# A change to a kernel

A Trainium2 kernel in raw Bass. Each change is traced through the code before it is run; then its result is given, and at the end why.

## The inputs

The reference program's inputs, by name, type and shape:

~~~text
x: float32 [6250, 128]
src: int32 [206250]
dst: int32 [206250]
edge_attr_128: float32 [206250, 128]
edge_attr_4: float32 [206250, 4]
edge_attr_8: float32 [206250, 8]
L0_gnn_W_l: float32 [128, 128]
L0_gnn_b_l: float32 [128]
L0_gnn_W_r: float32 [128, 128]
L0_gnn_b_r: float32 [128]
L0_gnn_W_e: float32 [128, 128]
L0_gnn_att: float32 [8, 16]
L0_gnn_b_att: float32 [128]
L0_gnn_W1: float32 [128, 512]
L0_gnn_b1: float32 [512]
L0_gnn_W2: float32 [512, 128]
L0_gnn_b2: float32 [128]
L0_gnn_g1: float32 [128]
L0_gnn_be1: float32 [128]
L0_gnn_g2: float32 [128]
L0_gnn_be2: float32 [128]
L1_gnn_W1_0e: float32 [32, 64]
L1_gnn_W1_1o: float32 [32, 64]
L1_gnn_W_mlp1: float32 [8, 64]
L1_gnn_W_mlp2: float32 [64, 64]
L1_gnn_Wp_00: float32 [64, 32]
L1_gnn_Wp_01: float32 [64, 32]
L1_gnn_Wp_10: float32 [64, 32]
L1_gnn_Wp_11: float32 [64, 32]
L1_gnn_W2_0e: float32 [64, 32]
L1_gnn_W2_1o: float32 [64, 32]
~~~

## The kernel

This version passes the check below. Parts that the changes do not touch are left out, as marked.

~~~python
import numpy as np
from contextlib import ExitStack
import concourse.bass as bass
from concourse import mybir
F32 = mybir.dt.float32
BF16 = mybir.dt.bfloat16
I32 = mybir.dt.int32
ALU = mybir.AluOpType
ACT = mybir.ActivationFunctionType
P = 128
N, E, D, H = 6250, 206250, 128, 8
O = D // H
# ... lines 13 to 15 left out
MUL, RADIAL, HID = 32, 8, 64
V3 = 3 * MUL
TG = 4
GE = TG * P
G = -(-E // GE)
T = G * TG
E_PAD = G * GE
# ... lines 23 to 27 left out
BLOCKS = BATCHES * NB + 1
# ... lines 29 to 31 left out
PEEL = G % U + U
# ... lines 33 to 41 left out
SELF_SCALE = MIX_C / float(np.sqrt(MUL))
FEAT_SCALE = 1.0 / float(np.sqrt(MUL))
CONV_SCALE = MIX_S / float(np.sqrt(2 * MUL) * np.sqrt(32.0) * np.sqrt(2.0))
CONV_SCALE_B = CONV_SCALE / float(np.sqrt(3.0))
class Step:
    def __init__(self, at, i=0, stride=U, turns=False):
        self.at, self.i, self.stride, self.turns = at, i, stride, turns
    def back(self, n):
        return Step(self.at - n, self.i, self.stride, self.turns)
    def index(self, scale=1, plus=0):
        base = self.at * scale + plus
        return self.i * (self.stride * scale) + base if self.turns else base
    def uses(self, n=1, by=1):
        base = (self.at // n + 1) * by
        return self.i * (self.stride // n * by) + base if self.turns else base
    def slot(self, n):
        return self.at % n
def at_least(eng, sem, value):
    if not isinstance(value, int) or value > 0:
        eng.wait_ge(sem, value)
# ... lines 62 to 81 left out
B = 12
SPAN = 2 * B
FIRST = G % B if G % B else B
LAST = [8, 4]
SIZES = [FIRST] + [B] * ((G - FIRST) // B - 1) + LAST
WHERE = [(s, j) for s, n in enumerate(SIZES) for j in range(n)]
STEADY = B + 7
SHORT = G - sum(LAST)
def message_steps():
    at = []
    for g, (s, j) in enumerate(WHERE):
        soonest = g - j + SIZES[s] - 1 + 8
        if s == 0:
            at.append(soonest + j)
        elif g + STEADY < SHORT:
            at.append(g + STEADY)
        else:
            at.append(max(soonest, SHORT, at[-1] + (at[-2] == at[-1])))
    return at
MESSAGE_AT = message_steps()
LOOP_FROM, AFTER_LOOP = FIRST + 2 * SPAN - 1, sum(LAST) + 1
JOBS = (G - AFTER_LOOP - LOOP_FROM) // SPAN
# ... lines 104 to 117 left out
class Ring:
    def __init__(self, nc, ctx, q):
        self.q = q
        self.idx = ctx.enter_context(nc.sbuf_tensor("ring_idx", [P, 2, B * TG], I32))
        self.rows = ctx.enter_context(nc.sbuf_tensor("ring_rows", [P, SPAN, TG, D], F32))
# ... lines 123 to 126 left out
    def load(self, eng, s, first, n):
        eng.dma_start(self.idx[:, s.slot(2), 0:n * TG], self.q["src_tiles"][:, bass.ds(first.index(TG), n * TG)]).then_inc(self.idx_loaded[s.slot(2)], 16)
    def gather(self, pool, k):
# ... lines 130 to 134 left out
        for t in range(TG):
            pool.indirect_dma_start(self.rows[:, b, t, :], None, self.q["xl"][:, :],
                                    bass.IndirectOffsetOnAxis(ap=self.idx[:, s.slot(2), j * TG + t:j * TG + t + 1], axis=0)
# ... lines 138 to 141 left out
class Ahead:
    def __init__(self, nc, ctx, sb, q, attn_acc):
        self.q = q
        self.resid = attn_acc[:, :, :, :].rearrange("p t h o -> p t (h o)")[:, :, 0:D]
        self.acc = ctx.enter_context(nc.sbuf_tensor("c_acc_conv", [P, BLOCKS, 2 * D], F32))
        self.edge4 = sb["xT"][:, 0:T * 4].rearrange("p (t c) -> p t c", c=4)
        self.idx = ctx.enter_context(nc.sbuf_tensor("ahead_idx", [P, T], I32))
        self.radial = ctx.enter_context(nc.sbuf_tensor("ahead_radial", [2 * RADIAL, 2, RADIAL_GROUPS, GE // 2], F32))
        self.rows = ctx.enter_context(nc.sbuf_tensor("ahead_rows", [P, U, TG, D], F32))
# ... lines 151 to 154 left out
    def load_edge4(self, eng):
        eng.dma_start(self.edge4, self.q["edge4_tiles"].rearrange("p (t c) -> p t c", c=4)).then_inc(self.edge4_loaded, 16)
    def load_idx(self, eng):
        eng.dma_start(self.idx[:, :], self.q["src_tiles"][:, 0:T]).then_inc(self.idx_loaded, 16)
    def load_radial(self, eng, k):
        b = k.slot(2 * RADIAL_GROUPS) // RADIAL_GROUPS
        eng.dma_start(self.radial[:, b, :, :].rearrange("p g e -> p (g e)"),
                      self.q["radial_halves"][:, bass.ds(k.index(GE // 2), RADIAL_GROUPS * (GE // 2))]).then_inc(self.radial_loaded[b], 16)
    def gather(self, pool, k):
        for t in range(TG):
            pool.indirect_dma_start(self.rows[:, k.slot(U), t, :], None, self.q["feat"][:, :],
                                    bass.IndirectOffsetOnAxis(ap=self.idx[:, bass.ds(k.index(TG, t), 1)], axis=0)
                                    ).then_inc(self.rows_gathered[k.slot(U)], 16)
def place(g):
    s, j = WHERE[g.at]
    return Step(s, g.i, SPAN // B, g.turns), j, SIZES[s]
def lines_in_slot(s):
    base = 16 * SAME_SLOT[s.at]
    return s.i * (16 * B) + base if s.turns else base
def messages(k, later, live):
    if k.turns:
        return [k.back(STEADY + later)]
    return [Step(g, 0, k.stride) for g, at in enumerate(MESSAGE_AT) if at + later == k.at]
# ... lines 178 to 182 left out
def bc(ap, axis, n):
    ap = ap.unsqueeze(axis)
    shape = list(ap.shape)
    shape[axis] = n
    return ap.broadcast_to(shape)
def set_up(nc, sb, q, out, acc, ring):
    with ExitStack() as ctx:
        def tile(name, shape, dt=F32):
            return ctx.enter_context(nc.sbuf_tensor("set_" + name, shape, dt))
# ... lines 192 to 206 left out
        last_all, same = tile("last_all", [H, T], I32), tile("same", [H, 2, G + 1])
        span, widest = tile("span", [1, G]), tile("widest", [1, 1])
# ... lines 209 to 241 left out
        with nc.Block() as block:
# ... lines 243 to 284 left out
            def _(dve):
# ... lines 286 to 294 left out
                for n in range(BATCHES):
                    dve.wait_ge(xl_projected, n + 1)
                    at_least(dve, xl_stored[n % ROW_SLOTS], n // ROW_SLOTS * 16)
                    nc.vector.tensor_tensor(rows[:, n % ROW_SLOTS, :, :], proj[:, n % 8, :].rearrange("p (t f) -> p t f", f=D), bc(sb["b_l"][:, :], 1, NB), ALU.add).then_inc(rows_ready, 1)
        with nc.Block() as block:
            @block.sync
            def _(sp):
                sp.dma_start(lines[:, :], q["dst_lines"]).then_inc(lines_loaded, 16)
                sp.dma_start(group_base[:, :], q["group_base"]).then_inc(lines_loaded, 16)
                for to, of in consts:
                    sp.dma_start(to, of).then_inc(consts_loaded, 16)
# ... lines 306 to 308 left out
                for to, of in later:
                    sp.dma_start(to, of).then_inc(ring.later_loaded, 16)
# ... lines 311 to 332 left out
            def _(act):
                for n in range(BATCHES + 1):
                    if n < BATCHES:
                        act.wait_ge(xr_projected, n + 1)
                        at_least(act, parts_stored[n % SLOTS], n // SLOTS * 16)
                        nc.scalar.activation(parts[:, n % SLOTS, :, 0, :], proj[:, n % 8, :].rearrange("p (t f) -> p t f", f=D), ACT.Copy).then_inc(high_ready, 1)
                    if n:
                        g = n - 1
                        act.wait_ge(rest_ready, g + 1)
                        nc.scalar.activation(parts[:, g % SLOTS, :, 1, :], proj[:, g % 8, :].rearrange("p (t f) -> p t f", f=D), ACT.Copy).then_inc(mid_ready, 1)
            @block.vector
            def _(dve):
# ... lines 345 to 355 left out
                dve.tensor_tensor(rel_lines[:, 0, :, :], ends, bc(group_base[:, :], 2, P), ALU.subtract).then_inc(rel_ready, 1)
# ... lines 357 to 365 left out
                dve.tensor_tensor(same[:, 0, 0:G], group_first, group_last, ALU.is_equal).then_inc(selects, 1)
                dve.tensor_tensor(same[:, 1, 1:G], group_first[:, 1:G], group_last[:, 0:G - 1], ALU.is_equal).then_inc(selects, 1)
# ... lines 368 to 377 left out
                dve.reduce_max(latest[:, :], late[:, :], mybir.AxisListType.X).then_inc(chain, 1)
# ... lines 379 to 382 left out
                dve.reduce_max(widest[:, :], span[:, :], mybir.AxisListType.X).then_inc(chain, 1)
# ... lines 384 to 389 left out
                dve.tensor_tensor(sb["csel"][:, :], same[:, 0, 0:G], same[:, 1, 0:G], ALU.mult).then_inc(selects, 1)
# ... lines 391 to 403 left out
def attention(nc, sb, q, out, acc, ring):
    with ExitStack() as ctx:
        def tile(name, shape, dt=F32):
            return ctx.enter_context(nc.sbuf_tensor("attn_" + name, shape, dt))
# ... lines 408 to 414 left out
        HX = H * OX
        ENDS, CHAIN, DROPS, FACTORS = TG * ROWS, TG * ROWS + 2 * B, TG * ROWS + 4 * B, TG * ROWS + 4 * B + H
# ... lines 417 to 455 left out
        TAIL = MESSAGE_AT[-1] + 2 - (G - 1)
# ... lines 457 to 468 left out
        def one_slot(g):
            return g.turns or LOOP_FROM - STEADY - 2 <= g.at < G - AFTER_LOOP - STEADY - 1
# ... lines 471 to 487 left out
        def node_row(name):
            return bc(sb["node_rows"][:, NODE_ROWS.index(name) * D:(NODE_ROWS.index(name) + 1) * D], 1, JB)
        def job_of(k):
            return Step(0, k.i, 1, True)
        def job_nodes(table, job):
            return q[table][bass.ds(job.index(JN), JN), :].rearrange("(t p) f -> p t f", p=P)
        def job_acc(job):
            return acc[:, bass.ds(job.index(JB), JB), :, :]
# ... lines 496 to 504 left out
        def hidden_chunk(pe, work, at, c, moving):
# ... lines 506 to 541 left out
        def gelu_on_dve(dve, work, done, c, at):
            u, y, square, top_of, bottom = leaky[:, 0, 0:JN], leaky[:, 1, 0:JN], fifth[:, 0, 0:JN], fifth[:, 1, 0:JN], far[:, 0:JB, :].rearrange("p t e -> p (t e)")
            links = 0
            def after():
                dve.wait_ge(erf_links, at.index(FC * ERF_LINKS, c * ERF_LINKS + links))
# ... lines 547 to 586 left out
        def job_on_dve(dve, work, job, settled, u):
# ... lines 588 to 618 left out
            if u == U_Y:
# ... lines 620 to 624 left out
                nc.vector.tensor_tensor(h[:, :, :].rearrange("p t (h o) -> p (t h) o", o=O), job_acc(job)[:, :, :, 0:O].rearrange("p t h o -> p (t h) o"),
                                        bc(den[:, :, :].rearrange("p t h -> p (t h)"), 2, O), ALU.mult).then_inc(job_dve, 1)
# ... lines 627 to 689 left out
        def _(sp):
            def run(wins):
                rows = NARROW * PARTS if wins == 1 else P
                rel_line = q["rel_group"] if wins == 1 else q["rel_tile"]
                def body(k, live):
# ... lines 695 to 698 left out
                    sp.dma_start(rel[0:rows, b, :], rel_line[bass.ds(k.index(GE), GE)].rearrange("(a n) -> a n", a=1)
                                 .partition_broadcast(rows).rearrange("p a n -> p (a n)")).then_inc(rel_loaded[b], 16)
                    sp.dma_start(attrT[:, b, :], q["attrT"][:, bass.ds(k.index(GE), GE)]).then_inc(attr_xr_loaded[b], 16)
                    for w in range(wins):
                        base = sp.value_load(sb["tile_base"][0:1, bass.ds(k.index(TG, w), 1)], min_val=0, max_val=N)
                        if wins == 1:
                            sp.dma_start(xr_win[0:rows, b, 0, 0, :], q["xr_parts"][bass.ds(base, NARROW), :].rearrange("n (c f) -> (n c) f", c=PARTS)).then_inc(attr_xr_loaded[b], 16)
                        else:
                            sp.dma_start(xr_win[:, b, w, :, :], q["xr_parts"][bass.ds(base, rows), :].rearrange("n (c f) -> n c f", c=PARTS)).then_inc(attr_xr_loaded[b], 16)
# ... lines 708 to 710 left out
                    if j == n // 2 and 0 < s.at < len(SIZES) - 1:
                        last = k.back(j + 1)
                        sp.wait_ge(rows_gathered[last.slot(NX)], last.uses(NX, 16 * TG))
                        ring.load(sp, s.back(-1), k.back(j - n), SIZES[s.at + 1])
                    sp.dma_start(limit[j * H:(j + 1) * H, s.slot(2), :], q["limit"][bass.ds(k.index(GE), GE + 1)].rearrange("(a n) -> a n", a=1)
                                 .partition_broadcast(H).rearrange("p a n -> p (a n)")).then_inc(limit_loaded[s.slot(2)], 16)
                    if wins == 1 and k.turns:
                        job_on_sp(sp, job_of(k), k.at - PEEL)
                load_x(sp, Step(0))
                steps(sp, G, PEEL, U, 0, body, END, wins == 1)
# ... lines 721 to 730 left out
        def _(pool):
            def body(k, live):
                if not live(0) or (not k.turns and k.at < EARLY):
                    return
                if k.turns or k.at >= NX:
# ... lines 736 to 738 left out
            steps(pool, G, PEEL, U, 0, body, END, True)
        @block.tensor
        def _(pe):
            ident = sb["ident"]
            pe.wait_ge(zeroed, 6)
            def run(wins):
                def body(k, live):
# ... lines 746 to 778 left out
                    for g in messages(k, 1, live):
# ... lines 780 to 782 left out
                        for t in range(TG):
                            to = sums_ps[:, sums_slot(g), 0:HX] if wins == 1 else sums_ps[:, t // 2, t % 2 * 256:t % 2 * 256 + HX]
                            last = nc.tensor.matmul(to, onehot[:, g.slot(2), t, :], msg[:, g.slot(2), t, :, :].rearrange("p h o -> p (h o)"),
                                                    start=wins > 1 or t == 0, stop=wins > 1 or t == TG - 1)
                        last.then_inc(sums_ready, 1)
                    if closing(k, 5, live):
                        s, n, _ = closing(k, 5, live)
                        pe.wait_ge(max_steps, s.index(MS, M_RIGHT))
                        to = turn_ps[0:n * H, s.slot(2), CHAIN:CHAIN + 2 * B].rearrange("p (a j) -> p a j", a=2)
                        nc.tensor.matmul(to[:, 0, 0:n], heads_of[:, 0:n * H], left[:, s.slot(2), B - n:B], start=True, stop=True)
                        nc.tensor.matmul(to[:, 1, 0:n], heads_of[:, 0:n * H], right[:, B - n + 1:B + 1], start=True, stop=True).then_inc(max_turns, 1)
# ... lines 794 to 800 left out
                    if k.turns:
                        u, c = k.at - PEEL, k.at - PEEL - U_HIDDEN
# ... lines 803 to 811 left out
                steps(pe, G, PEEL, U, TAIL, body, END, wins == 1)
# ... lines 813 to 818 left out
        def _(act):
            def body(k, live):
# ... lines 821 to 833 left out
                for g in messages(k, 0, live):
                    at_least(act, onehot_ready, g.back(1).uses())
                    for t in range(TG):
                        nc.scalar.activation(far[:, t, :], sb["iota"][:, :], ACT.Abs, bias=sb["dst_pos"][:, bass.ds(g.index(TG, t), 1)], scale=-1.0).then_inc(far_ready, 1)
# ... lines 838 to 840 left out
                if k.turns:
                    if k.at - PEEL == U_HIDDEN:
                        act.wait_ge(ring.later_loaded, 16 * LATER)
                    job_on_act(act, IN_LOOP, job_of(k), k.at - PEEL)
            steps(act, G, PEEL, U, TAIL, body, END, True)
        @block.vector
        def _(dve):
            ident = sb["ident"]
            dve.memset(att_pad[:, :], 0.0).then_inc(zeroed, 1)
            nc.vector.reduce_sum(head_of[:, :], ident[0:ROWS, 0:ROWS].rearrange("p (j h) -> p h j", h=H), mybir.AxisListType.X).then_inc(zeroed, 1)
            nc.vector.reduce_sum(group_of[:, :], ident[0:ROWS, 0:ROWS].rearrange("p (j h) -> p j h", h=H), mybir.AxisListType.X).then_inc(zeroed, 1)
            dve.tensor_copy(heads_of[:, :].rearrange("p (j h) -> p j h", h=H), bc(ident[0:H, 0:H], 1, B)).then_inc(zeroed, 1)
# ... lines 853 to 857 left out
            def run(wins):
                rows, row = (NARROW * PARTS, sb["window_row"]) if wins == 1 else (P, sb["row"])
                def body(k, live):
# ... lines 861 to 864 left out
                    for n in messages(k, 2 if wins == 1 else 1, live):
                        s, j, _ = place(n)
                        first = n.index(2 * wins)
                        block_of = [dve.value_load(sb["tile_block"][0:1, bass.ds(n.index(TG, w), 1)], min_val=0, max_val=BLOCKS - 2) for w in range(wins)]
                        at_least(dve, acc_steps, first)
                        if j == 0:
                            old = acc[:, bass.ds(block_of[0], 1), :, :].rearrange("p b h o -> p (b h) o")
                            nc.vector.tensor_tensor(old, old, bc(turn_ps[:, s.slot(2), FACTORS:FACTORS + H], 2, OX), ALU.mult).then_inc(factored, 1)
                            dve.wait_ge(factored, s.uses())
                        dve.wait_ge(sums_ready, n.uses())
                        for w in range(wins):
                            if w:
                                dve.wait_ge(acc_steps, first + 2 * w)
                            for part in range(2):
                                to = acc[:, bass.ds(block_of[w] + part, 1), :, :].rearrange("p b h o -> p (b h o)")
                                sums = sums_ps[:, sums_slot(n), 0:HX] if wins == 1 else sums_ps[:, w // 2, w % 2 * 256:w % 2 * 256 + HX]
                                nc.vector.scalar_tensor_tensor(out=to, in0=sums, scalar=sb["pass_on" if part else "keep"][:, bass.ds(n.index(TG, w), 1)], in1=to,
                                                               op0=ALU.mult, op1=ALU.add).then_inc(acc_steps, 1)
                    if closing(k, 7, live):
# ... lines 884 to 889 left out
                        nc.vector.tensor_scalar(drop_row[:, :], sb["iota"][0:H, :], sb["first_pos"][:, bass.ds(g.back(n - 1).index(), 1)], drop[:, :],
                                                ALU.is_equal, ALU.mult).then_inc(max_steps, 1)
                    if closing(k, 6, live):
# ... lines 893 to 896 left out
                        nc.vector.tensor_tensor(picked[0:R, :, 0:n], chain, bc(group_of[0:R, 0:n], 1, 2), ALU.mult).then_inc(max_steps, 1)
                        dve.wait_ge(max_steps, s.index(MS, M_PICKED))
                        nc.vector.reduce_sum(carry[0:R, :], picked[0:R, :, 0:n], mybir.AxisListType.X).then_inc(max_steps, 1)
# ... lines 900 to 905 left out
                    if closing(k, 5, live):
# ... lines 907 to 912 left out
                        nc.vector.tensor_tensor_scan(left[:, b, B - n + 1:B + 1], sb["csel"][:, bass.ds(first.index(), n)], at_ends[:, 1, :],
                                                     before, ALU.min, ALU.max).then_inc(max_steps, 1)
                        nc.vector.tensor_tensor_scan(right[:, B - n:B][:, ::-1], sb["dsel"][:, bass.ds(first.index(), n)], at_ends[:, 0, ::-1],
                                                     -BIG, ALU.min, ALU.max).then_inc(max_steps, 1)
                    if closing(k, 4, live):
# ... lines 918 to 929 left out
                        nc.vector.tensor_tensor(ends[0:R, :, 0:n], bc(group_of[0:R, 0:n], 1, 2), bc(top[0:R, 0:GE:GE - 1], 2, n), ALU.mult).then_inc(max_steps, 1)
                    for g in messages(k, 0, live):
# ... lines 932 to 935 left out
                        to = msg[:, g.slot(2), :, :, :]
                        weights = turn_ps[:, s.slot(2), 0:TG * ROWS].rearrange("p (t r) -> p t r", t=TG)[:, :, j * H:(j + 1) * H]
                        nc.vector.tensor_copy(to[:, :, :, O], weights)
                        nc.vector.tensor_tensor(to[:, :, :, 0:O], xl_rows[:, g.slot(NX), :, :].rearrange("p t (h o) -> p t h o", o=O),
                                                bc(weights, 3, O), ALU.mult).then_inc(msg_ready, 1)
# ... lines 941 to 945 left out
                    if wins == 1 and k.turns:
                        job_on_dve(dve, IN_LOOP, job_of(k), lambda: dve.wait_ge(acc_steps, k.back(STEADY + 2).uses(1, 2 * wins)), k.at - PEEL)
                steps(dve, G, PEEL, U, TAIL, body, END, wins == 1)
                if wins > 1:
                    with dve.Fori(0, JOBS) as i:
                        for u in range(U):
                            job_on_dve(dve, AFTER, Step(0, i, 1, True), lambda: dve.wait_ge(acc_steps, 2 * wins * G), u)
# ... lines 953 to 955 left out
def update_nodes(nc, sb, q, out, acc, done_with, ahead):
    with ExitStack() as ctx:
        def tile(name, shape, dt=F32):
            return ctx.enter_context(nc.sbuf_tensor("upd_" + name, shape, dt))
# ... lines 960 to 1003 left out
        def nodes(table, k):
            return q[table][bass.ds(k.index(BN, UPD_FROM * P), BN), :].rearrange("(t p) f -> p t f", p=P)
        @block.sync
        def _(sp):
            def body(k, live):
# ... lines 1009 to 1011 left out
                if not k.turns and k.at == 3:
# ... lines 1013 to 1026 left out
        def _(pool):
# ... lines 1028 to 1032 left out
            def body(k, live):
# ... lines 1034 to 1037 left out
                if live(1):
# ... lines 1039 to 1041 left out
                    to = h_bias[:, g.slot(2), :, :]
                    nc.gpsimd.tensor_tensor(to, h[:, g.slot(2), :, :], bc(node_row("g1"), 1, NB), ALU.mult).then_inc(h_scaled, 1)
                    pool.wait_ge(h_scaled, g.uses())
                    nc.gpsimd.tensor_tensor(to, to, bc(shift[:, :], 1, NB), ALU.add).then_inc(h_bias_ready, 1)
                if live(0):
# ... lines 1047 to 1049 left out
                    nc.gpsimd.tensor_tensor(x_bias[:, k.slot(2), :, :], rows, bc(node_row("b_att"), 1, NB), ALU.add).then_inc(x_bias_ready, 1)
                    pool.wait_ge(x_bias_ready, k.uses())
                    nc.gpsimd.tensor_tensor(rows, rows, bc(node_row("be2"), 1, NB), ALU.add).then_inc(x_be2_ready, 1)
                if live(3):
                    invert(norm_x2, k.back(3))
                if k.at == UPD_BATCHES:
# ... lines 1056 to 1101 left out
        def _(act):
            def body(k, live):
# ... lines 1104 to 1109 left out
                if live(3):
# ... lines 1111 to 1113 left out
                    nc.scalar.activation(x2T[:, :], x2T_ps[:, :], ACT.Copy).then_inc(x2T_ready, 1)
# ... lines 1115 to 1118 left out
                if live(3):
# ... lines 1120 to 1122 left out
                    nc.scalar.activation(feat[:, g.slot(2), :, :], table_ps[:, :, 0:D], ACT.Copy, scale=FEAT_SCALE).then_inc(feat_ready, 1)
            steps(act, UPD_BATCHES, PN, UN, LAGS, body)
        @block.vector
        def _(dve):
# ... lines 1127 to 1148 left out
            def normalise(norm, to, of, g):
                dve.wait_ge(norm.rstd_ready, g.uses())
                for t in range(NB):
                    last = nc.vector.tensor_scalar(to[:, t, :], of[:, t, :], norm.moments[:, t, 0:1], norm.rstd[:, t:t + 1], ALU.subtract, ALU.mult)
                return last
            dve.tensor_scalar(sb["W_convA"][:, :], sb["W_convA"][:, :], CONV_SCALE, None, ALU.mult)
            dve.tensor_scalar(sb["W_convB"][0:3 * MUL, :], sb["W_convB"][0:3 * MUL, :], CONV_SCALE, None, ALU.mult)
            dve.tensor_scalar(sb["W_convB"][3 * MUL:P, :], sb["W_convB"][3 * MUL:P, :], CONV_SCALE_B, None, ALU.mult)
# ... lines 1157 to 1160 left out
            def body(k, live):
                o, z = k.back(2), k.back(3)
                hs, vs = Chain(h_links, k.index(H_LINKS)), Chain(v_links, o.index(V_LINKS))
                h_k, v_o = h[:, k.slot(2), :, :], v[:, o.slot(2), :, :]
                if live(0):
                    here = acc[:, bass.ds(k.index(NB, UPD_FROM), NB), :, :].rearrange("p t h o -> p (t h) o")[:, :, 0:O]
                    hs.wait()
                    at_least(dve, h_ready, k.back(1).uses())
                    hs.link(nc.vector.tensor_tensor(y[:, :, :].rearrange("p t (h o) -> p (t h) o", o=O), here,
                                                    bc(den[:, 1, bass.ds(k.index(NB), NB), :].rearrange("p t h -> p (t h)"), 2, O), ALU.mult))
                if live(2):
                    dve.wait_ge(ffn_ready, o.uses())
                    dve.wait_ge(h_bias_ready, o.uses())
                    at_least(dve, x2_ready, o.back(2).uses())
                    vs.wait()
                    vs.link(nc.vector.tensor_tensor(v_o, ffn_ps[:, :, :], h_bias[:, o.slot(2), :, :], ALU.add))
                if live(0):
                    dve.wait_ge(x_bias_ready, k.uses())
                    hs.wait()
                    hs.link(nc.vector.tensor_tensor(y[:, :, :], y[:, :, :], x_bias[:, k.slot(2), :, :], ALU.add))
                if live(2):
                    measure(vs, norm_v, v_o)
                if live(0):
                    measure(hs, norm_h, y)
                if live(2):
                    aggregate(vs, norm_v)
                if live(0):
                    aggregate(hs, norm_h)
                if live(2):
                    spread(vs, norm_v)
                if live(0):
                    spread(hs, norm_h)
                if live(3):
                    at_least(dve, self_ready, z.back(2).uses())
                    normalise(norm_x2, x2[:, z.slot(2), :, :], v[:, z.slot(2), :, :], z).then_inc(x2_ready, 1)
                if live(2):
                    vs.link(normalise(norm_v, v_o, v_o, o))
                if live(0):
                    at_least(dve, h_turned, k.back(2).uses())
                    at_least(dve, h_bias_ready, k.back(2).uses())
                    normalise(norm_h, h_k, y, k).then_inc(h_ready, 1)
                if live(2):
                    vs.wait()
                    vs.link(nc.vector.tensor_tensor(v_o, v_o, bc(node_row("g2"), 1, NB), ALU.mult))
                if live(2):
                    dve.wait_ge(x_be2_ready, o.uses())
                    vs.wait()
                    vs.link(nc.vector.tensor_tensor(v_o, v_o, x_rows[:, o.slot(4), :, :], ALU.add))
                if live(2):
                    measure(vs, norm_x2, v_o)
                if live(4):
                    g = k.back(4)
                    dve.wait_ge(feat_ready, g.uses())
                    nc.vector.scalar_tensor_tensor(out=resid[:, bass.ds(g.index(NB, UPD_FROM), NB), :], in0=table_ps[:, :, D:2 * D], scalar=SELF_SCALE,
                                                   in1=x2[:, g.slot(2), :, :], op0=ALU.mult, op1=ALU.add).then_inc(self_ready, 1)
                if live(2):
                    at_least(dve, x2_ready, o.back(1).uses())
                    aggregate(vs, norm_x2)
                    spread(vs, norm_x2)
            steps(dve, UPD_BATCHES, PN, UN, LAGS, body)
def convolution(nc, sb, q, out, ahead):
    with ExitStack() as ctx:
        def tile(name, shape, dt=F32):
            return ctx.enter_context(nc.sbuf_tensor("conv_" + name, shape, dt))
        def bank(name, shape):
            return ctx.enter_context(nc.psum_tensor("conv_" + name, shape, F32))
# ... lines 1227 to 1232 stand in the diff
        acc, rows, radial, edge4 = ahead.acc, ahead.rows, ahead.radial, ahead.edge4
        idx_loaded, radial_loaded, rows_gathered, edge4_loaded = ahead.idx_loaded, ahead.radial_loaded, ahead.rows_gathered, ahead.edge4_loaded
# ... lines 1235 to 1246 stand in the diff
        zeroed = sem("zeroed")
        onehot_ready, hid1_ready, gelu1_ready, hid2_ready, gelu2_ready = sem("onehot_ready"), sem("hid1_ready"), sem("gelu1_ready"), sem("hid2_ready"), sem("gelu2_ready")
# ... lines 1249 to 1255 stand in the diff
        turned = [sb["W2"][:, :, :], sb["node_rows"][:, 0:NB * P].rearrange("p (t n) -> p t n", t=NB)]
        stats, moments = tile("stats", [P, NB, 6]), tile("moments", [P, NB, 2])
        spread, rstd, error = tile("spread", [P, NB]), tile("rstd", [P, NB]), tile("error", [P, NB])
        fin_pe, fin_dve, aggregate_turn, done_ready, stored = sem("fin_pe"), sem("fin_dve"), sem("aggregate_turn"), sem("done_ready"), sem("stored")
        PE_TURN0, PE_TURN1, PE_OUT = range(1, 4)
        FPS = 3
        FIN_LINKS = (["turned0", "turned1", "v", "stats", "moments", "spread", "halved", "guess"]
                     + [f"{part}{n}" for n in range(3) for part in ("square", "error", "better")])
        FAT = {link: n + 1 for n, link in enumerate(FIN_LINKS)}
        FDS = len(FIN_LINKS)
        def fin_tiles(j):
            return range(j * NB, min((j + 1) * NB, -(-N // P)))
        def fin_settled(j):
            return G if j == FIN_JOBS - 1 else (j + 1) * FIN_EVERY + FIN_AFTER
        def fin_pieces(step):
            found = []
            for j in range(FIN_JOBS - 1):
                u = step - fin_settled(j) - TAIL
                if fin_settled(j) + TAIL + 7 <= G + TAIL:
                    found += [(j, u // 2, None)] if u in (0, 2, 4) else []
                    found += [(j, None, {1: 0, 3: 1, 5: 2, 6: 3}[u])] if u in (1, 3, 5, 6) else []
                elif 0 <= u < 4:
                    found.append((j, u if u < 3 else None, u))
            return found
        def fin_on_pe(pe, j, piece, settled):
            if piece == 0:
                pe.wait_ge(acc_steps, settled)
            if piece < 2:
                at_least(pe, fin_dve, j * FDS + FAT["turned0"] if piece else (j - 1) * FDS + FAT["turned1"])
                for n, t in enumerate(fin_tiles(j)):
                    last = nc.tensor.transpose(turn_ps[:, n, :], acc[:, t, piece * D:(piece + 1) * D], sb["ident"][:, :])
            else:
                pe.wait_ge(fin_dve, j * FDS + FAT["turned1"])
                for n, t in enumerate(fin_tiles(j)):
                    nc.tensor.matmul(out_ps[:, n, :], turned[0][:, n, :], sb["W_convA"][:, :], start=True, stop=False)
                    last = nc.tensor.matmul(out_ps[:, n, :], turned[1][:, n, :], sb["W_convB"][:, :], start=False, stop=True)
            last.then_inc(fin_pe, 1)
        def fin_on_dve(dve, j, piece):
            tiles = fin_tiles(j)
            n = len(tiles)
            v = resid[:, tiles[0]:tiles[0] + n, :]
            def after(link):
                dve.wait_ge(fin_dve, j * FDS + FAT[link])
            if piece < 2:
                dve.wait_ge(fin_pe, j * FPS + (PE_TURN0, PE_TURN1)[piece])
                at_least(dve, fin_pe, (j - 1) * FPS + PE_OUT)
                nc.vector.tensor_copy(turned[piece][:, 0:n, :], turn_ps[:, 0:n, :]).then_inc(fin_dve, 1)
            if piece == 2:
                dve.wait_ge(fin_pe, j * FPS + PE_OUT)
                nc.vector.tensor_tensor(v, out_ps[:, 0:n, :], v, ALU.add).then_inc(fin_dve, 1)
                after("v")
                for t in range(n):
                    last = nc.vector.bn_stats(stats[:, t, :], v[:, t, :])
                last.then_inc(fin_dve, 1)
            if piece == 3:
                after("stats")
                dve.sem_inc(aggregate_turn, 1)
                for t in range(n):
                    last = nc.vector.bn_aggr(moments[:, t, :], stats[:, t, :])
                last.then_inc(fin_dve, 1)
                after("moments")
                nc.vector.tensor_scalar(spread[:, 0:n], moments[:, 0:n, 1], LN_EPS, None, ALU.add).then_inc(fin_dve, 1)
                after("spread")
                nc.vector.tensor_scalar(rstd[:, 0:n].bitcast(I32), spread[:, 0:n].bitcast(I32), 1, None, ALU.arith_shift_right).then_inc(fin_dve, 1)
# ... lines 1320 to 1336 left out
        def _(sp):
            def body(k, live):
                if not live(0) or k.at % RADIAL_GROUPS or (not k.turns and k.at < ND):
                    return
                sp.wait_ge(hid1_ready, k.back(RADIAL_GROUPS + 1).uses())
                ahead.load_radial(sp, k)
            steps(sp, G, PEEL, U, 0, body, written_out=True)
            for j in range(FIN_JOBS):
                sp.wait_ge(done_ready, j + 1)
                if (j + 1) * FN <= N:
                    sp.dma_start(out[j * FN:(j + 1) * FN, :].rearrange("(t p) f -> p t f", p=P), resid[:, j * NB:(j + 1) * NB, :]).then_inc(stored, 16)
                else:
                    for t in fin_tiles(j):
                        n = min(P, N - t * P)
                        sp.dma_start(out[t * P:t * P + n, :], resid[0:n, t, :]).then_inc(stored, 16)
            sp.wait_ge(stored, 16 * (N // FN + (len(fin_tiles(FIN_JOBS - 1)) if N % FN else 0)))
        @block.gpsimd
        def _(pool):
            def body(k, live):
                if not live(0) or (not k.turns and k.at < AHEAD):
                    return
                if k.turns or k.at >= NX:
                    pool.wait_ge(vals_ready, k.back(NX).uses())
                    pool.sem_inc(ahead.pool_turn, 1)
                ahead.gather(pool, k)
            steps(pool, G, PEEL, U, 0, body, written_out=True)
        @block.tensor
        def _(pe):
            def run(wins):
                def body(k, live):
                    if live(4):
                        g = k.back(4)
                        pe.wait_ge(vals_ready, g.uses())
                        pe.wait_ge(onehot_ready, g.uses())
                        at_least(pe, acc_steps, g.back(2 if wins == 1 else 1).uses(1, 2 * wins))
                        for t in range(TG):
                            to = sums_ps[:, g.slot(2), 0:DX] if wins == 1 else sums_ps[:, t // 2, t % 2 * DX:(t % 2 + 1) * DX]
                            last = nc.tensor.matmul(to, onehot[:, g.slot(2), t, :], vals[:, g.slot(2), t, :], start=wins > 1 or t == 0, stop=wins > 1 or t == TG - 1)
                        last.then_inc(sums_ready, 1)
                    if live(2):
                        g = k.back(2)
                        pe.wait_ge(gelu2_ready, g.uses())
                        at_least(pe, vals_ready, g.back(2).uses())
                        for c in range(2):
                            last = nc.tensor.matmul(w_ps[:, g.slot(2), c:TG:2, :], hid2[:, g.slot(2), c * P:(c + 1) * P], sb["Wp"][:, :, :], start=True, stop=True)
                        last.then_inc(w_ready, 1)
                    if live(1):
                        g = k.back(1)
                        pe.wait_ge(gelu1_ready, g.uses())
                        at_least(pe, gelu2_ready, g.back(1).uses())
                        nc.tensor.matmul(hid2_ps[:, 0:HE], sb["mlp2"][:, :], hid1[:, g.slot(2), :], start=True, stop=True).then_inc(hid2_ready, 1)
                    if live(0):
                        pe.wait_ge(radial_loaded[k.slot(ND) // RADIAL_GROUPS], k.uses(ND, 16))
                        at_least(pe, gelu1_ready, k.back(1).uses())
                        nc.tensor.matmul(hid1_ps[:, 0:HE], sb["mlp1"][:, :], radial[:, k.slot(ND) // RADIAL_GROUPS, k.slot(RADIAL_GROUPS), :], start=True, stop=True).then_inc(hid1_ready, 1)
                    if wins == 1:
                        for j, piece, _ in fin_pieces(k.index()):
                            if piece is not None:
                                fin_on_pe(pe, j, piece, 2 * fin_settled(j))
                steps(pe, G, PEEL, U, TAIL, body, written_out=wins == 1)
                for j in range(FIN_JOBS - 1 if wins == 1 else 0, FIN_JOBS):
                    for piece in range(3):
                        fin_on_pe(pe, j, piece, 2 * wins * G)
            by_width(pe, sb["narrow"], run)
        @block.scalar
        def _(act):
            act.wait_ge(edge4_loaded, 16)
            def body(k, live):
# ... lines 1405 to 1413 stand in the diff
                    act.wait_ge(hid2_ready, g.uses())
                    at_least(act, w_ready, g.back(2).uses())
                    nc.scalar.activation(hid2[:, g.slot(2), :], hid2_ps[:, 0:HE], ACT.Gelu_apprx_tanh, scale=1.0 / float(np.sqrt(HID))).then_inc(gelu2_ready, 1)
                if live(0):
                    act.wait_ge(hid1_ready, k.uses())
                    at_least(act, hid2_ready, k.back(2).uses())
                    nc.scalar.activation(hid1[:, k.slot(2), :], hid1_ps[:, 0:HE], ACT.Gelu_apprx_tanh, scale=1.0 / float(np.sqrt(RADIAL))).then_inc(gelu1_ready, 1)
            steps(act, G, PEEL, U, TAIL, body, written_out=True)
        @block.vector
        def _(dve):
            dve.memset(acc[:, BLOCKS - LENT:BLOCKS, :], 0.0).then_inc(zeroed, 1)
            dve.wait_ge(zeroed, 1)
            dve.wait_ge(edge4_loaded, 16)
            def run(wins):
                def body(k, live):
                    if live(3):
                        g = k.back(3)
                        at_least(dve, sums_ready, g.back(2).uses())
                        for t in range(TG):
                            last = nc.vector.tensor_scalar(onehot[:, g.slot(2), t, :], sb["iota"][:, :], sb["dst_pos"][:, bass.ds(g.index(TG, t), 1)], None, ALU.is_equal)
                        last.then_inc(onehot_ready, 1)
                    if live(5):
                        g = k.back(5)
                        first = g.index(2 * wins)
                        for w in range(wins):
                            at = dve.value_load(sb["tile_block"][0:1, bass.ds(g.index(TG, w), 1)], min_val=0, max_val=BLOCKS - 2)
                            here, beyond = acc[:, bass.ds(at, 1), :].rearrange("p b f -> p (b f)"), acc[:, bass.ds(at + 1, 1), :].rearrange("p b f -> p (b f)")
                            sums = sums_ps[:, g.slot(2), 0:DX] if wins == 1 else sums_ps[:, w // 2, w % 2 * DX:(w % 2 + 1) * DX]
                            tile_at = bass.ds(g.index(TG, w), 1)
                            if w == 0:
                                dve.wait_ge(sums_ready, g.uses())
                            at_least(dve, acc_steps, first + 2 * w if w else first)
                            nc.vector.scalar_tensor_tensor(out=here, in0=sums, scalar=sb["keep"][:, tile_at], in1=here,
                                                           op0=ALU.mult, op1=ALU.add).then_inc(acc_steps, 1)
                            nc.vector.scalar_tensor_tensor(out=beyond, in0=sums, scalar=sb["pass_on"][:, tile_at], in1=beyond,
                                                           op0=ALU.mult, op1=ALU.add).then_inc(acc_steps, 1)
                    if live(3):
                        g = k.back(3)
                        s = g.slot(2)
# ... lines 1453 to 1474 stand in the diff
                                fin_on_dve(dve, j, piece)
                steps(dve, G, PEEL, U, TAIL, body, written_out=wins == 1)
                for j in range(FIN_JOBS - 1 if wins == 1 else 0, FIN_JOBS):
                    for piece in range(4):
                        fin_on_dve(dve, j, piece)
            by_width(dve, sb["narrow"], run)
def program(nc, q, out):
    with ExitStack() as ctx:
        def tile(name, shape, dt=F32):
            return ctx.enter_context(nc.sbuf_tensor(name, shape, dt))
        sb = {}
        for name, shape in (("W_l", [P, D]), ("W_r", [P, D]), ("W_e", [P, D]), ("W1", [P, FF]), ("W2", [P, FC, D]), ("b1", [P, FC]), ("norm_columns", [P, 2]),
                            ("b_l", [P, D]), ("b_r", [P, 2]), ("node_rows", [P, len(NODE_ROWS) * D]),
                            ("mlp1", [2 * RADIAL, 2 * HID]), ("mlp2", [2 * HID, 2 * HID]), ("Wp", [2 * HID, 2, D]), ("W_feat", [P, 2 * D]),
                            ("W_convA", [P, D]), ("W_convB", [P, D]), ("ident", [P, P]), ("att_block", [P, H]),
                            ("iota", [P, P]), ("minus_half", [P, NB]), ("one", [P, 1]), ("row", [P, 1]), ("window_row", [P, 1]),
                            ("dst_pos", [P, T]), ("first_pos", [H, G]), ("csel", [H, G]), ("dsel", [H, G]), ("keep", [P, T]), ("pass_on", [P, T]),
                            ("xT", [P, N_PAD])):
            sb[name] = tile("c_" + name, shape)
        for name, n in (("tile_base", T), ("tile_block", T), ("narrow", 1)):
            sb[name] = tile("c_" + name, [1, n], I32)
        with nc.sbuf_tensor("c_acc_attn", [P, BLOCKS, H, OX], F32) as acc:
            with ExitStack() as rows:
                ring = Ring(nc, rows, q)
                done_with = set_up(nc, sb, q, out, acc, ring)
                attention(nc, sb, q, out, acc, ring)
            with ExitStack() as later:
                ahead = Ahead(nc, later, sb, q, acc)
                update_nodes(nc, sb, q, out, acc, done_with, ahead)
                convolution(nc, sb, q, out, ahead)
def conv_weights(w):
    out = {name: np.zeros(shape, np.float32) for name, shape in (
        ("mlp1", (2 * RADIAL, 2 * HID)), ("mlp2", (2 * HID, 2 * HID)), ("Wp", (2 * HID, 2 * D)),
        ("W_feat", (P, 2 * D)), ("W_convA", (P, D)), ("W_convB", (P, D)))}
    for half in range(2):
        hid = slice(half * HID, (half + 1) * HID)
        out["mlp1"][half * RADIAL:(half + 1) * RADIAL, hid] = w["W_mlp1"]
        out["mlp2"][hid, hid] = w["W_mlp2"]
        out["Wp"][hid, half * D:(half + 1) * D] = np.concatenate([w["Wp_" + path] for path in ("00", "10", "01", "11")], axis=1)
    out["W_feat"][0:MUL, 0:MUL] = w["W1_0e"][:, 0:MUL]
    out["W_feat"][0:MUL, D:D + MUL] = w["W1_0e"][:, MUL:2 * MUL]
    out["W_convA"][0:MUL, 0:MUL] = w["W2_0e"][0:MUL, :]
    out["W_convB"][3 * MUL:4 * MUL, 0:MUL] = w["W2_0e"][MUL:2 * MUL, :]
    for c in range(3):
        lo = MUL * (c + 1)
        out["W_feat"][MUL + c:D:3, lo:lo + MUL] = w["W1_1o"][:, 0:MUL]
        out["W_feat"][MUL + c:D:3, D + MUL + c:2 * D:3] = w["W1_1o"][:, MUL:2 * MUL]
        out["W_convA"][lo:lo + MUL, MUL + c:D:3] = w["W2_1o"][MUL:2 * MUL, :]
        out["W_convB"][MUL * c:MUL * (c + 1), MUL + c:D:3] = w["W2_1o"][0:MUL, :]
    return out
def kernel(**inputs):
    import concourse.bacc as bacc
    from concourse.bass_utils import run_bass_kernel_spmd as run
    a = {k: np.asarray(v) for k, v in inputs.items()}
    def padded(x, n, value=0):
        return np.concatenate([x, np.full((n - x.shape[0],) + x.shape[1:], value, x.dtype)])
    dst = padded(a["dst"], E_PAD, N)
    x_pad = padded(a["x"], N_PAD)
    arrays = {k: np.ascontiguousarray(v) for k, v in a.items()
              if k.startswith("L0") and k[len("L0_gnn_"):] not in NODE_ROWS + ("b1", "b_r")}
    arrays |= {
        "x_pad": x_pad,
        "xT": np.ascontiguousarray(x_pad.T),
        "b_r_column": np.ascontiguousarray(a["L0_gnn_b_r"][:, None]),
# ... lines 1539 to 1545 left out
        "radial_halves": np.ascontiguousarray(padded(a["edge_attr_8"], RADIAL_GROUPS * -(-G // RADIAL_GROUPS) * GE)
# ... lines 1547 to 1562 left out
~~~

## The check

Each version is built for the chip and then run in the instruction-level simulator with its race detector on. The run must end, and the outputs must be finite and agree with the reference within bounds. A version can fail by a data race, a semaphore race, a deadlock, NaN or inf, wrong values, a read of memory that it has not written, or a refusal by the build. The simulator fills memory that was never written with NaN and refuses most reads of bytes that still belong to an earlier tile. The race detector takes semaphore waits and drains, with what follows from them, as order. Queue order serves between TensorE's matmuls and transposes, except in the row-tile case below; on another engine it does not order a compute instruction's write after an earlier compute instruction's read, whatever the distance. It also counts as data races, when nothing orders them, two engines on one PSUM bank and 32-partition quadrant, reads included; two matmuls from different row tiles of one tiling mode into one bank and quadrant; and two Pool instructions in which different Q7 cores both read or both write the same 16 partitions, the cores being counted from each operand's start partition. A wait on an engine's compute instruction covers its earlier compute instructions. Most reads of SBUF or PSUM bytes last written under another tensor's name are refused, padding included.

## Change 1, to the kernel above

~~~diff
--- before.py
+++ after.py
@@ -1227,6 +1227,7 @@
         def sem(name):
             return ctx.enter_context(nc.semaphore("conv_" + name))
         NX = 8
+        EDGE_GROUPS = 4
         ND = 2 * RADIAL_GROUPS
         HE = GE // 2
         DX = 2 * D
@@ -1235,12 +1236,11 @@
         onehot = tile("onehot", [P, 2, TG, P])
         hid1 = tile("hid1", [2 * HID, 2, HE])
         hid2 = tile("hid2", [2 * HID, 2, HE])
-        scaled = tile("scaled", [P, 2, TG, 2 * MUL])
         dots = sb["W1"][:, 0:TG * V3].rearrange("p (t c w) -> p t c w", t=TG, c=3)
-        dot = tile("dot", [P, 2, TG, MUL])
-        scal = tile("scal", [P, TG, MUL])
+        dot = tile("dot", [P, TG, MUL])
         vals = tile("vals", [P, 2, TG, DX])
         hid1_ps = bank("hid1_ps", [2 * HID, GE])
+        edge_ps = hid1_ps[:, HE:HE + 2 * EDGE_GROUPS * TG * 3].rearrange("p (b g t c) -> p b g t c", b=2, t=TG, c=3)
         hid2_ps = bank("hid2_ps", [2 * HID, GE])
         w_ps = bank("w_ps", [P, 2, TG, D])
         sums_ps = bank("sums_ps", [P, 2, GE])
@@ -1249,7 +1249,7 @@
         w_ready, scaled_ready, products, vals_ready = sem("w_ready"), sem("scaled_ready"), sem("products"), sem("vals_ready")
         sums_ready, acc_steps = sem("sums_ready"), sem("acc_steps")
         TAIL = 5
-        PRODUCTS = 5
+        PRODUCTS = 4
         resid = ahead.resid
         turn_ps = bank("turn_ps", [P, NB, P])
         out_ps = bank("out_ps", [P, NB, D])
@@ -1405,9 +1405,13 @@
                 if live(2):
                     g = k.back(2)
                     act.wait_ge(w_ready, g.uses())
-                    at_least(act, vals_ready, g.back(2).uses())
+                    if g.at % EDGE_GROUPS == 0:
+                        n = min(EDGE_GROUPS, G - g.index())
+                        nc.scalar.activation(edge_ps[:, g.slot(2 * EDGE_GROUPS) // EDGE_GROUPS, 0:n, :, :].rearrange("p g t c -> p (g t) c"),
+                                             edge4[:, bass.ds(g.index(TG), n * TG), 1:4], ACT.Copy)
                     for t in range(TG):
-                        nc.scalar.activation(scaled[:, g.slot(2), t, :], w_ps[:, g.slot(2), t, 0:2 * MUL], ACT.Copy,
+                        scaled = w_ps[:, g.slot(2), t, 0:2 * MUL]
+                        nc.scalar.activation(scaled, scaled, ACT.Copy,
                                              scale=edge4[:, bass.ds(g.index(TG, t), 1), 0:1].rearrange("p t c -> p (t c)")).then_inc(scaled_ready, 1)
                 if live(1):
                     g = k.back(1)
@@ -1453,22 +1457,22 @@
                         r = rows[:, g.slot(NX), :, :]
                         e0 = r[:, :, 0:MUL]
                         e1 = r[:, :, MUL:D].rearrange("p t (c w) -> p t c w", c=3)
-                        a1 = bc(edge4[:, bass.ds(g.index(TG), TG), 1:4], 3, MUL)
+                        a1 = bc(edge_ps[:, g.slot(2 * EDGE_GROUPS) // EDGE_GROUPS, g.slot(EDGE_GROUPS), :, :], 3, MUL)
                         to, w = vals[:, s, :, :], w_ps[:, s, :, :]
+                        scal = w[:, :, 2 * MUL:3 * MUL]
                         at_least(dve, vals_ready, g.back(1).uses())
+                        dve.wait_ge(scaled_ready, g.uses(1, TG))
                         dve.wait_ge(rows_gathered[g.slot(NX)], g.uses(NX, 16 * TG))
                         nc.vector.tensor_tensor(dots[:, :, :, :], e1, a1, ALU.mult).then_inc(products, 1)
-                        dve.wait_ge(scaled_ready, g.uses(1, TG))
-                        nc.vector.tensor_tensor(scal[:, :, :], w[:, :, 2 * MUL:3 * MUL], e0, ALU.mult).then_inc(products, 1)
+                        nc.vector.tensor_tensor(scal, scal, e0, ALU.mult).then_inc(products, 1)
+                        nc.vector.tensor_tensor(to[:, :, 0:MUL], w[:, :, 0:MUL], e0, ALU.mult)
                         dve.wait_ge(products, g.index(PRODUCTS, 1))
-                        nc.vector.tensor_tensor(dot[:, 0, :, :], dots[:, :, 0, :], dots[:, :, 1, :], ALU.add).then_inc(products, 1)
-                        nc.vector.tensor_tensor(to[:, :, 0:MUL], scaled[:, s, :, 0:MUL], e0, ALU.mult)
+                        nc.vector.reduce_sum(dot[:, :, :], dots[:, :, :, :].rearrange("p t c w -> p t w c"), mybir.AxisListType.X).then_inc(products, 1)
+                        nc.vector.tensor_tensor(to[:, :, MUL:D].rearrange("p t (c w) -> p t c w", c=3), e1, bc(w[:, :, MUL:2 * MUL], 2, 3), ALU.mult)
+                        dve.wait_ge(products, g.index(PRODUCTS, 2))
+                        nc.vector.tensor_tensor(to[:, :, D:D + V3].rearrange("p t (c w) -> p t c w", c=3), bc(scal, 2, 3), a1, ALU.mult).then_inc(products, 1)
                         dve.wait_ge(products, g.index(PRODUCTS, 3))
-                        nc.vector.tensor_tensor(dot[:, 1, :, :], dot[:, 0, :, :], dots[:, :, 2, :], ALU.add).then_inc(products, 1)
-                        nc.vector.tensor_tensor(to[:, :, MUL:D].rearrange("p t (c w) -> p t c w", c=3), e1, bc(scaled[:, s, :, MUL:2 * MUL], 2, 3), ALU.mult)
-                        nc.vector.tensor_tensor(to[:, :, D:D + V3].rearrange("p t (c w) -> p t c w", c=3), bc(scal[:, :, :], 2, 3), a1, ALU.mult).then_inc(products, 1)
-                        dve.wait_ge(products, g.index(PRODUCTS, 4))
-                        nc.vector.tensor_tensor(to[:, :, D + V3:DX], dot[:, 1, :, :], w[:, :, 3 * MUL:4 * MUL], ALU.mult).then_inc(vals_ready, 1)
+                        nc.vector.tensor_tensor(to[:, :, D + V3:DX], dot[:, :, :], w[:, :, 3 * MUL:4 * MUL], ALU.mult).then_inc(vals_ready, 1)
                     if wins == 1:
                         for j, _, piece in fin_pieces(k.index()):
                             if piece is not None:
~~~

### Trace

1. Hunks in order.
 - `EDGE_GROUPS = 4` is added.
 - SBUF tiles `scaled` and `scal` go; `dot` loses its slot dimension. `edge_ps` is a view of `hid1_ps`, columns HE onward.
 - `PRODUCTS` goes from 5 to 4.
 - ScalarE: the `vals_ready` wait goes. Every fourth group a Copy of `edge4` columns 1:4 goes into `edge_ps`. The scaling now works in place in `w_ps`.
 - VectorE: `a1` comes from `edge_ps`, `scal` lives in `w_ps`, the two adds become one `reduce_sum`, and the waits are renumbered.

2. Sizes. GE = 4*128 = 512 and HE = 256. `hid1_ps` is [128, 512] fp32, 2048 bytes per partition, exactly one bank. `edge_ps` takes 2*4*4*3 = 96 columns, 256 to 351. The view fits, and it lies in the same bank and the same four quadrants as the matmul output `hid1_ps[:, 0:HE]`. SBUF only shrinks, so no sum is needed.

3. Last copy. G = ceil(206250/512) = 403, T = 1612. Starts are g = 0, 4, ..., 400; at 400, n = min(4, 3) = 3, so columns 1600 to 1611 of `edge4` are read, within T. The destination `(g t)` has 12 columns of 3. Slots: g 0-3 use half 0, g 4-7 half 1, g 8 half 0 again. The act body is called with `written_out=True`; the helper `steps` is left out, so its indices are not judged here.

4. Is each `edge_ps` value written before it is read? The Copy for g = 0 precedes the four scalings of g = 0 on ScalarE, and VectorE waits `scaled_ready` at `g.uses(1, TG)`, 4 for g = 0. A wait on a ScalarE instruction covers its earlier ones. Groups 1 to 3 wait for later counts. Written first, under the name `hid1_ps`.

5. Does rewriting half 0 at g = 8 hit a reader of groups 0-3? ScalarE first waits `w_ready` for 8, and TensorE before that waits `vals_ready` for g = 6, whose instruction follows VectorE's reads for 0-3. The line `at_least(pe, vals_ready, g.back(2).uses())` orders it.

6. The removed `vals_ready` wait on ScalarE guarded the old `scaled` slots. The new target is the w_ps slot of g, and `w_ready` for g comes after TensorE's wait for `vals_ready` of g-2, the last reader of that slot. The bank is alternate (TG*D = 512 columns per slot), so neighbouring groups use different banks. Closed.

7. VectorE counters. Increments on `products` per group: dots, scal, `reduce_sum`, the V3 product: four, matching `PRODUCTS`. For g = 0: wait 1 covers dots before the reduce, wait 2 covers `scal` before its use, wait 3 covers `dot` before the last product. The reduce takes c innermost of `p t w c`, three values, which equals the old two adds. The writes to `vals` slot s come after the onehot block's wait on `sums_ready` of g-2, so the old reader is done.

8. The instruction `tensor_tensor(to[:, :, D:D + V3]..., bc(scal, 2, 3), a1, ALU.mult)`: `scal` is `w_ps` columns and `a1` is `edge_ps`. Both tensor inputs lie in PSUM. The Trainium skill's PSUM page allows one VectorE tensor input from PSUM, and says a second one is read as zeros without an error. On the chip that zeroes the V3 part of `vals`. Whether the build refuses it or the simulator models it is not shown.

9. Do engines meet in the `hid1_ps` bank? Take step k = 2. TensorE's order is: live(2) w matmuls of g = 0 with `w_ready`, then live(1) hid2 of group 1 after `gelu1_ready` for 1, then live(0) `hid1_ps[:, 0:HE]` for k = 2, after `gelu1_ready` for group 1. ScalarE at step 2 waits `w_ready` for g = 0 and issues the Copy into `edge_ps`. What must precede hid1 of k = 2 on the ScalarE side is gelu1 of group 1, done in ScalarE's step 1. What precedes the Copy on the TensorE side is the w matmul of g = 0, issued before hid1 of 2. So neither the matmul waits for the Copy nor the Copy for the matmul. TensorE writes and ScalarE writes one bank and quadrant, unordered. The columns differ, but the PSUM page says disjoint columns of a bank still collide.

10. Middle trip, VectorE against TensorE. VectorE's group g reads `a1` after `scaled_ready` of g, done in ScalarE's step g+2. TensorE's hid1 of g+3 needs gelu1 of g+2 and, through its earlier work in step g+3, only `vals_ready` of g-1. With g = 100: the matmul for 103 needs `vals_ready` through 99, not 100, so it may run during VectorE's `dots` product of group 100. Nothing orders the two.

11. ScalarE's gelu1 for 102 reads `hid1_ps[:, 0:HE]` after the scalings of 100, while VectorE is on group 100 reading `edge_ps`. Two engines read one bank with no wait between, again counted.

12. At the last copy, g = 400, the Copy runs in step 402 and the hid1 matmul of 402, the last one, is open in the same way. The matmul's `start=True` clears bits, not data, so the edge values themselves would survive; the objection is the simultaneous access.

13. The remaining operands: ScalarE in-place fp32 in `w_ps` is a 4-byte write, legal; VectorE's `scal` write in PSUM is fp32 too, with one PSUM input and `e0` in SBUF.

14. Weighing. The bank sharing of steps 9 to 11 follows from printed waits and appears already at k = 2, before group 0's products. The two-PSUM-input product comes later in that group, and would lead only if the build refused it, which no printed line shows. The forecast is a data race on the `hid1_ps` bank.

Verdict before the run: it fails with a data race (chance of passing: 3 in 100).

### Result

The version was refused by the build.

~~~text
AssertionError: tensor_tensor: in0 and in1 cannot both be in PSUM; an instruction reads at most one non-scalar input from PSUM (copy one to SBUF first)
  line 79, in by_width: run(1)
  line 1480, in run: steps(dve, G, PEEL, U, TAIL, body, written_out=wins == 1)
  line 64, in steps: body(Step(k, 0, unroll), lambda lag, k=k: 0 <= k - lag < total)
  line 1473, in body: nc.vector.tensor_tensor(to[:, :, D:D + V3].rearrange("p t (c w) -> p t c w", c=3), bc(scal, 2, 3), a1, ALU.mult).then_inc(products, 1)
~~~

## Trying a fix

Step 8: line 1473 multiplies `scal` in `w_ps` by `a1` in `edge_ps`; both lie in PSUM. Steps 9 to 11 give `edge_ps` an unordered bank. The printed tensors occupy at least eight banks, so `a1` must come from `edge4`, and `edge_ps` goes.

~~~diff
--- before.py
+++ after.py
@@ -1228,5 +1228,4 @@
             return ctx.enter_context(nc.semaphore("conv_" + name))
         NX = 8
-        EDGE_GROUPS = 4
         ND = 2 * RADIAL_GROUPS
         HE = GE // 2
@@ -1241,5 +1240,4 @@
         vals = tile("vals", [P, 2, TG, DX])
         hid1_ps = bank("hid1_ps", [2 * HID, GE])
-        edge_ps = hid1_ps[:, HE:HE + 2 * EDGE_GROUPS * TG * 3].rearrange("p (b g t c) -> p b g t c", b=2, t=TG, c=3)
         hid2_ps = bank("hid2_ps", [2 * HID, GE])
         w_ps = bank("w_ps", [P, 2, TG, D])
@@ -1406,8 +1404,4 @@
                     g = k.back(2)
                     act.wait_ge(w_ready, g.uses())
-                    if g.at % EDGE_GROUPS == 0:
-                        n = min(EDGE_GROUPS, G - g.index())
-                        nc.scalar.activation(edge_ps[:, g.slot(2 * EDGE_GROUPS) // EDGE_GROUPS, 0:n, :, :].rearrange("p g t c -> p (g t) c"),
-                                             edge4[:, bass.ds(g.index(TG), n * TG), 1:4], ACT.Copy)
                     for t in range(TG):
                         scaled = w_ps[:, g.slot(2), t, 0:2 * MUL]
@@ -1458,5 +1452,5 @@
                         e0 = r[:, :, 0:MUL]
                         e1 = r[:, :, MUL:D].rearrange("p t (c w) -> p t c w", c=3)
-                        a1 = bc(edge_ps[:, g.slot(2 * EDGE_GROUPS) // EDGE_GROUPS, g.slot(EDGE_GROUPS), :, :], 3, MUL)
+                        a1 = bc(edge4[:, bass.ds(g.index(TG), TG), 1:4], 3, MUL)
                         to, w = vals[:, s, :, :], w_ps[:, s, :, :]
                         scal = w[:, :, 2 * MUL:3 * MUL]
~~~

Every product now has at most one PSUM input, and nothing but hid1 and its gelu touches the `hid1_ps` bank. In-place scaling, `scal` in `w_ps` and `reduce_sum` stay. The four `products` increments and waits 1, 2 and 3 are unchanged, and each `w_ps` slot is handed on through `w_ready`, `scaled_ready` and `vals_ready`. The remaining risk is an operand form that the refusal kept the rest of the build and the simulator from judging, such as the permuted reduce. A pass is likely. Chance of passing: 89 in 100.

The patched version passed the check.

The pass shows that no product keeps two PSUM inputs; the patched version was not run on a chip. It cures the fault but gives up the PSUM copy of the edge values. No run tested the bank race alone. "must come from `edge4`" is too strong: an SBUF `scal` mends the operand pair, though not the race.

## Why change 1 failed

The build states the operand rule itself, and the skill's PSUM page gives the same limit for VectorE: one tensor input from PSUM, a second being read as zeros without an error. Before the change the old `scal` tile and `edge4` were both in SBUF, so the product had no PSUM input. The change moved both sides at once; either move alone would have kept this instruction legal.

The trace in hindsight. Step 8 found the cause but left its outcome open: "Whether the build refuses it or the simulator models it is not shown." The check counts a refusal by the build as a failure, and both memories could be read from `scal` on `w_ps` and `a1` on `edge_ps`.

Step 14 went wrong by ranking by time inside the run: the race "appears already at k = 2, before group 0's products". The builder check on this pair fires as the instruction is emitted, so it precedes every race.

The race of steps 9 to 12 follows from the printed waits, but no run showed it, since no program was built from the failing version. The patched version does not have it, because nothing there puts edge data in the `hid1_ps` bank. The counts in steps 2, 3 and 7 hold. Step 1 misnames the dimension that `dot` loses: it was no slot, since `dot[:, 0, :, :]` held the sum of two components and `dot[:, 1, :, :]` the sum of all three.

To carry over. When a change moves a VectorE operand into PSUM, check every instruction that uses the moved name for a second PSUM tensor input, since the builder refuses such a pair. Rank a breach of an operand rule that the builder checks ahead of any race, because it is met in the build, before the version is run in the simulator.
